# A change to a kernel

A Trainium2 kernel in raw Bass. Each change is traced through the code before it is run; then its result is given, and at the end why.

## The inputs

The reference program's inputs, by name, type and shape:

~~~text
x: float32 [8, 256, 128]
ctx_1024: float32 [8, 1601, 128]
mask_BxS2_bf0: bool [8, 1601]
g_xattn: float32 [1]
g_ffn: float32 [1]
L0_xattn_Wq: float32 [128, 1024]
L0_xattn_bq: float32 [1024]
L0_xattn_Wk: float32 [128, 1024]
L0_xattn_bk: float32 [1024]
L0_xattn_Wv: float32 [128, 1024]
L0_xattn_bv: float32 [1024]
L0_xattn_Wo: float32 [1024, 128]
L0_xattn_bo: float32 [128]
L0_ffn_W1: float32 [8, 128, 512]
L0_ffn_b1: float32 [8, 512]
L0_ffn_W2: float32 [8, 512, 128]
L0_ffn_b2: float32 [8, 128]
L0_ffn_Wr: float32 [128, 8]
L0_ffn_br: float32 [8]
~~~

## The kernel

This version passes the check below. Parts that the changes do not touch are left out, as marked.

~~~python
import concourse.bass as bass
from concourse import mybir
from contextlib import ExitStack
fp32 = mybir.dt.float32
bf16 = mybir.dt.bfloat16
i32 = mybir.dt.int32
u8 = mybir.dt.uint8
ALU = mybir.AluOpType
ACT = mybir.ActivationFunctionType
AX = mybir.AxisListType
P = 128
B, S, D = 8, 256, 128
SK = 1601
H, DK = 16, 64
# ... lines 15 to 17 left out
PAIRS = H // 2
FC = F // P
W3 = 3 * P
AHEAD = 3
SUMS = 2
SLOTS = 8
TSLOTS = 8
SHARED = B * PAIRS - 5
SCALE = DK ** -0.5
MASKED = -1e30 / SCALE
FLOOR = 5e29
# ... lines 29 to 39 left out
EARLY = ((B - 1) * S - E * (P - 1) + P - 1) // P
TURNS = (MT - EARLY) // RING
# ... lines 42 to 47 stand in the diff
    def up(self, instruction):
        instruction.then_inc(self.sem, 1)
        self.n += 1
    def wait(self):
        self.engine.wait_ge(self.sem, self.base + self.n)
# ... lines 53 to 57 left out
def settle(engine):
    engine.nop(nofuse=True)
def wait(engine, sem, value):
    if not isinstance(value, int) or value > 0:
        engine.wait_ge(sem, value)
def flamingo_layer(nc, x, ctx_in, mask, g_attn, g_ffn, wq, bq, wk, bk, wv, bv, wo, bo, w1, b1, w2, b2, wr, br, out):
    ctx = ExitStack()
    with ctx:
        def sb(name, shape, dt=fp32):
            return ctx.enter_context(nc.sbuf_tensor(name, shape, dt))
        def pb(name):
            return ctx.enter_context(nc.psum_tensor(name, [P, 512], fp32))
        def sem(name):
            return ctx.enter_context(nc.semaphore(name))
# ... lines 72 to 77 left out
        x_norm = sb("x_norm", [P, QT, D])
        ctx_now = sb("ctx_now", [P, QT, D])
        in_T = sb("in_T", [P, 2 * S])
        xT, cT = in_T[:, 0:S], in_T[:, S:2 * S]
        q_T = sb("q_T", [P, PAIRS, S])
# ... lines 83 to 89 stand in the diff
        row_sum = sb("row_sum", [P, SLOTS, QT])
        row_fix = sb("row_fix", [P, SLOTS, QT])
        row_inv = sb("row_inv", [P, SLOTS, QT])
        causal = sb("causal", [P, W3])
        mask_now = sb("mask_now", [P, W3])
# ... lines 95 to 112 left out
        NB = 3 * PAIRS + E * FC
        bias_rows = sb("bias_rows", [NB, P])
        bias_T = sb("bias_T", [P, NB])
# ... lines 116 to 125 left out
        ident = sb("ident", [P, P])
        before = sb("before", [P, P], bf16)
# ... lines 128 to 188 left out
        ps_s = [pb("ps_s0"), pb("ps_s1")]
        ps_t = [pb("ps_t0"), pb("ps_t1")]
        ps_o = pb("ps_o")
# ... lines 192 to 197 stand in the diff
        ps_wvo, ps_blind = ps_w[:, 0:D], ps_w[:, S:S + QT * B]
        ps_mean, ps_y = ps_w[:, 0:P], ps_w[:, P:P + D]
        kv_banks, q_banks = [ps_t[0], ps_t[1], ps_o], [ps_q, ps_kv, ps_w]
        ps_x = ps_s
        ps_h = ps_t
        ps_out = [ps_o, ps_kv]
# ... lines 204 to 216 left out
        xnorm_ready, ctxnow_ready = sem("xnorm_ready"), sem("ctxnow_ready")
        inT_done, inT_ready = sem("inT_done"), sem("inT_ready")
# ... lines 219 to 225 stand in the diff
        inv_ready, prob_ready = sem("inv_ready"), sem("prob_ready")
        probT_done, probT_kept, probT_act = sem("probT_done"), sem("probT_kept"), sem("probT_act")
        pv_done, oT_kept = sem("pv_done"), sem("oT_kept")
        wo_done, x2_ready = sem("wo_done"), sem("x2_ready")
# ... lines 230 to 236 left out
        wvT_done, wvT_kept, wvo_done, wvo_kept = sem("wvT_done"), sem("wvT_kept"), sem("wvo_done"), sem("wvo_kept")
        blind_ready, blind_kept = sem("blind_ready"), sem("blind_kept")
# ... lines 239 to 322 left out
        def _(pool):
# ... lines 324 to 347 left out
            g.tensor_scalar(e_less[:, :], iota_i[:, 0:E], -1000.0, None, ALU.add).then_inc(const_ready, 1)
# ... lines 349 to 367 left out
            def normalise(p, h, slot):
                if h == 0:
                    pool.wait_ge(inv_ready, p + 1)
                    settle(pool)
                for t, (lo, hi) in enumerate(((0, P), (P, W3))):
                    g.tensor_scalar(prob[:, slot, lo:hi], prob[:, slot, lo:hi], row_inv[:, slot, t:t + 1], 1.0,
                                    ALU.mult, ALU.mult).then_inc(prob_ready, 1)
            def sum_context(b):
                pool.wait_ge(ld_ctx, 32 * b + 32)
                g.tensor_tensor(ctx_buf[:, 0:6, :], ctx_buf[:, 0:6, :], ctx_buf[:, 6:12, :], ALU.add
                                ).then_inc(half_summed, 1)
                pool.wait_ge(half_summed, b + 1)
                g.tensor_tensor(ctx_buf[:, 9:12, :], ctx_buf[:, 0:3, :], ctx_buf[:, 3:6, :], ALU.add
                                ).then_inc(csum_ready, 1)
            def residual_of(b):
                wait(pool, x2_ready, 2 * b)
                pool.wait_ge(ld_x[1], 16)
                pool.wait_ge(y_kept, b + 1)
                g.tensor_tensor(residual[:, :, :], x_nat[:, bass.ds(b * QT, QT), :],
                                tg_bo[:, None, :].to_broadcast([P, QT, D]), ALU.add).then_inc(base_ready, 1)
                g.tensor_tensor(blind_y[:, :, :], tg_mean[:, None, :].to_broadcast([P, QT, D]),
                                blind_col[:, bass.ds(b, 1), :].rearrange("p o t -> p (o t)")[:, :, None].to_broadcast(
                                    [P, QT, D]), ALU.mult).then_inc(blindy_ready, 1)
                pool.wait_ge(base_ready, b + 1)
                pool.wait_ge(blindy_ready, b + 1)
                g.tensor_tensor(residual[:, :, :], residual[:, :, :], blind_y[:, :, :], ALU.add
                                ).then_inc(residual_ready, 1)
            def scatter(b, tiles=range(QT)):
                pool.wait_ge(slots_ready, b + 1)
                settle(pool)
                for t in tiles:
                    g.indirect_dma_start(out=sorted_rows[:, :],
                                         out_offset=bass.IndirectOffsetOnAxis(ap=slot_i[:, t:t + 1], axis=0),
                                         in_=rows[:, t, :], in_offset=None).then_inc(scattered, 16)
            def batch(b, first=False, last=False):
                for j in range(PAIRS):
# ... lines 404 to 425 stand in the diff
            pool.wait_ge(tg_ready, 1)
# ... lines 427 to 433 stand in the diff
                pool.wait_ge(out_ready, tile + 1)
                settle(pool)
# ... lines 436 to 453 left out
        def _(act):
            s = nc.scalar
            def context_now(b):
                act.wait_ge(ld_c[1], 16 * (B - 1))
                wait(act, inT_done, b)
                s.activation(ctx_now[:, :, :], ctx_nat[:, bass.ds(b * QT, QT), :], ACT.Copy
                             ).then_inc(ctxnow_ready, 1)
            def keep_inT(b):
                act.wait_ge(inT_done, b + 1)
                s.activation(in_T[:, :], ps_q[:, :], ACT.Copy).then_inc(inT_ready, 1)
            def keep_q(p, j, bank=ps_q):
                act.wait_ge(q_done, p + 1)
                s.activation(q_T[:, j, :], bank[:, 0:S], ACT.Identity,
                             bias=bias_T[:, j:j + 1]).then_inc(q_act, 1)
            def keep_kv(p, j, bank=ps_kv):
                act.wait_ge(kv_done, p - 1)
                s.activation(k_T[:, j, :], bank[:, 0:S], ACT.Identity,
                             bias=bias_T[:, PAIRS + j:PAIRS + j + 1]).then_inc(k_kept, 1)
                s.activation(v_nat[:, :, j * P:(j + 1) * P],
                             bank[:, S:2 * S].rearrange("p (t n) -> p t n", t=QT), ACT.Copy).then_inc(v_kept, 1)
            def keep_oT(b, p, j, done):
                act.wait_ge(pv_done, done)
# ... lines 476 to 489 stand in the diff
                s.activation(prob_T[:, slot % TSLOTS, :], ps_t[slot % 2][:, 0:W3], ACT.Copy).then_inc(probT_act, 1)
            def keep_wvT(half):
                act.wait_ge(wvT_done, half + 1)
                s.activation(wv_T[:, half * (PAIRS // 2):(half + 1) * (PAIRS // 2), :],
                             ps_w[:, :].rearrange("p (c n) -> p c n", n=P), ACT.Copy).then_inc(wvT_kept, 1)
            def keep_wvo():
                act.wait_ge(wvo_done, 1)
                s.activation(wvo[:, :], ps_wvo, ACT.Copy).then_inc(wvo_kept, 1)
                s.activation(blind_col[:, :, :], ps_blind.rearrange("p (t b) -> p b t", t=QT), ACT.Copy
                             ).then_inc(blind_kept, 1)
            def keep_mean(b):
                act.wait_ge(mean_done, b + 1)
                s.activation(ctx_mean[:, :], ps_mean, ACT.Copy).then_inc(mean_kept, 1)
            def keep_y(b):
                act.wait_ge(y_done, b + 1)
                wait(act, residual_ready, b)
                s.activation(tg_mean[:, :], ps_y, ACT.Identity, scale=tg[:, 0:1]).then_inc(y_kept, 1)
            def keep_x2T(b):
                act.wait_ge(x2T_done, b + 1)
# ... lines 509 to 537 stand in the diff
                    elif j % 2 == 1:
                        for i in (j - 1, j):
                            keep_oT(b, 8 * b + i, i, 8 * b + j + 1)
# ... lines 541 to 550 left out
                        for tile in range(2):
                            early_w1(tile)
# ... lines 553 to 560 stand in the diff
                expert = expert_of(tile)
                act.wait_ge(residual_ready, B)
                s.activation(w1_now[:, tile, :], packs[:, bass.ds(expert, 1), 0:W2_AT], ACT.Copy
                             ).then_inc(w1_early, 1)
            for i, b_ in enumerate((bq, bk, bv)):
# ... lines 566 to 569 left out
            s.activation(cT, ps_s[0][:, 0:S], ACT.Copy).then_inc(first_cT_ready, 1)
            act.wait_ge(biasT_done, 1)
            s.activation(bias_T[:, :], ps_w[:, 0:NB], ACT.Copy).then_inc(biasT_ready, 1)
            act.wait_ge(biasT_ready, 1)
            def first_k(j):
                act.wait_ge(k01_done, j + 1)
                s.activation(k_T[:, j, :], kv_banks[j][:, 0:S], ACT.Identity,
                             bias=bias_T[:, PAIRS + j:PAIRS + j + 1]).then_inc(k_kept, 1)
            def first_v(j):
                act.wait_ge(v01_done, 1)
                s.activation(v_nat[:, :, j * P:(j + 1) * P],
                             ps_o[:, j * S:(j + 1) * S].rearrange("p (t n) -> p t n", t=QT), ACT.Copy
                             ).then_inc(v_kept, 1)
            def last_q(j):
                act.wait_ge(q_done, j + 1)
# ... lines 585 to 591 left out
            s.activation(xT, ps_s[1][:, 0:S], ACT.Copy).then_inc(inT_ready, 1)
# ... lines 593 to 599 left out
            for j in range(4, PAIRS):
                keep_kv(j, j, kv_banks[(j - 2) % 3])
            exponentials(2)
            for j in range(PAIRS - 2, PAIRS):
                last_q(j)
            act.wait_ge(ld_small, 16 * 5)
# ... lines 606 to 612 stand in the diff
                s.activation(tile_T[:, r % 2, :], ps_x[r % 2][:, 0:P], ACT.Copy).then_inc(tileT_kept, 1)
            def keep_hidden(tile, r):
# ... lines 615 to 635 left out
        def _(dve):
# ... lines 637 to 673 left out
            def batch_scales(b, step):
                lo, hi = b * QT, (b + 1) * QT
# ... lines 676 to 680 left out
            def normalise_x(b):
                wait(dve, inT_done, b)
                for t in range(QT):
                    i = b * QT + t
                    v.tensor_scalar(x_norm[:, t, :], x_nat[:, bass.ds(i, 1), :], mv[:, bass.ds(i, 1), 0],
                                    rstd[:, bass.ds(i, 1)], ALU.subtract, ALU.mult).then_inc(xnorm_ready, 1)
            def mask_of(b):
                for lo, hi, keys in ((0, P, P), (P, W3, S)):
# ... lines 689 to 703 stand in the diff
                                     ALU.max))
            def invert_sums(p, slot):
                wait(dve, prob_ready, 4 * (p + 1) - 2 * SLOTS)
                n.wait()
                v.reciprocal(row_inv[:, slot:slot + 2, :], row_fix[:, slot:slot + 2, :]).then_inc(inv_ready, 1)
            def keep_probT(p, h, slot):
                head = 2 * p + h
# ... lines 711 to 716 stand in the diff
                    dve.wait_ge(wo_done, b + 1)
                    dve.wait_ge(residual_ready, b + 1)
                    wait(dve, scattered, 16 * QT * b)
                    for t in range(QT):
                        v.scalar_tensor_tensor(out=rows[:, t, 0:D], in0=bank[:, t * D:(t + 1) * D],
                                               scalar=tg[:, 0:1], in1=residual[:, t, :], op0=ALU.mult, op1=ALU.add
                                               ).then_inc(x2_ready, 1)
                    n.up(v.tensor_copy(rows[:, :, 2 * D].bitcast(i32), token_ids[:, bass.ds(b * QT, QT)]))
                elif step == 1:
                    dve.wait_ge(x2_ready, 2 * (b + 1))
# ... lines 727 to 743 left out
            def choose(b, step):
# ... lines 745 to 761 left out
                elif step == 5:
                    n.wait()
                    mine = pick[:, :, None].to_broadcast([P, QT, E])
                    v.tensor_tensor(choice_b[:, :, :], number, mine, ALU.is_equal).then_inc(choice_ready, 1)
                    n.up(v.tensor_tensor(choice[:, :, :], number, mine, ALU.is_equal))
            def place(b, step):
# ... lines 768 to 781 left out
            def sum_context(b):
                dve.wait_ge(csum_ready, b + 1)
                wait(dve, mean_done, b)
                v.reduce_sum(ctx_sum[:, :], ctx_buf[:, 9:13, :].rearrange("p j d -> p d j"), AX.X
                             ).then_inc(ctx_sum_ready, 1)
# ... lines 787 to 870 left out
            def early_w2(tile):
                if tile == 0:
                    dve.wait_ge(early_table_ready, 1)
                    dve.wait_ge(ld_ffn, 16 * (E + 2))
                    dve.wait_ge(q_done, 8 * B)
# ... lines 876 to 878 left out
            def between(b, j, at, first, last):
                here = 6 * j + at
                if first:
# ... lines 882 to 886 left out
                    if 30 <= here < 41:
                        norm_scales(2 * QT, NT, here - 30)
                    if 24 <= here < 26:
                        bias_columns(here - 24)
                    if here == 19:
                        sum_context(0)
# ... lines 893 to 908 stand in the diff
                for step in LAST_NORM.get(here, ()):
                    second_norm(b - 1, step)
                for step in LAST_CHOOSE.get(here, ()):
                    choose(b - 1, step)
                for step in LAST_PLACE.get(here, ()):
                    place(b - 1, step)
                for step in LAST_TABLE.get(here, ()):
                    early_table(step)
                if here == EMPTY_AT:
                    dve.wait_ge(empty_done, 1)
                    v.tensor_tensor(empty[0:E, :], ps_c[0], b2_s[:, :], ALU.add).then_inc(empty_kept, 1)
                    for q in range(1, P // QUAD):
                        v.tensor_copy(empty[q * QUAD:q * QUAD + E, :], ps_c[q]).then_inc(empty_kept, 1)
                if here == REST_AT:
                    dve.wait_ge(rest_done, 1)
                    v.tensor_tensor(rest[:, :], ps_rest, b2_s[:, :], ALU.add).then_inc(rest_ready, 1)
                if here in EARLY_W2:
                    early_w2(EARLY_W2.index(here))
# ... lines 927 to 935 stand in the diff
                    for h in range(2):
                        if ahead:
                            maximum(p + AHEAD, h, (2 * (j + AHEAD) + h) % SLOTS)
                        between(b, j, h, first, last)
# ... lines 940 to 948 stand in the diff
                        dve.wait_ge(max_ready, 4 * 8 * (b + 1))
                        mask_of(b + 1)
                    if first:
                        if j == 2:
                            n.up(v.tensor_copy(mask_f[:, :], mask_rows[:, :]))
# ... lines 954 to 959 stand in the diff
            for step in range(8):
                batch_scales(0, step)
            n.wait()
            normalise_x(0)
# ... lines 964 to 967 left out
            def first_q(j):
                dve.wait_ge(q_done, j + 1)
# ... lines 970 to 1005 left out
            batch(0, first=True)
            dve.wait_ge(ld_small, 16 * 5)
# ... lines 1008 to 1014 stand in the diff
                if part == 0:
# ... lines 1016 to 1026 left out
            def finish(tile, r):
                dve.wait_ge(y2_done, tile + 1)
                dve.wait_ge(based, tile + 1)
                v.scalar_tensor_tensor(out=tile_out[:, r, :], in0=ps_out[r % 2][:, 0:D], scalar=tg[:, 1:2],
                                       in1=tile_in[:, r, 0:D], op0=ALU.mult, op1=ALU.add).then_inc(out_ready, 1)
# ... lines 1032 to 1039 left out
            v.tensor_copy(x2_T[:, :], ps_w[:, S:2 * S]).then_inc(x2T_kept, 1)
# ... lines 1041 to 1072 left out
        def _(pe):
            t_ = nc.tensor
            def mm(out_, lhsT, rhs, start=True, stop=True, loose=False):
                return t_.matmul(out_, lhsT, rhs, start=start, stop=stop, skip_group_check=loose)
            def input_transposes(b):
                pe.wait_ge(xnorm_ready, 2 * b + 2)
                pe.wait_ge(ctxnow_ready, b)
                all_q_kept(b - 1)
                for t in range(QT):
                    t_.transpose(ps_q[:, t * P:(t + 1) * P], x_norm[:, t, :], ident[:, :])
                for t in range(QT):
                    last = t_.transpose(ps_q[:, S + t * P:S + (t + 1) * P], ctx_now[:, t, :], ident[:, :])
                last.then_inc(inT_done, 1)
            def all_q_kept(b):
                if isinstance(b, int) and b == 0:
# ... lines 1088 to 1096 stand in the diff
                    all_q_kept(b - 1)
                else:
                    q_kept(b, j - 1)
                mm(ps_q[:, 0:S], wq_s[:, j * P:(j + 1) * P], xT).then_inc(q_done, 1)
            def keys_and_values(j, bank):
                mm(bank[:, 0:S], wk_s[:, j * P:(j + 1) * P], cT)
# ... lines 1103 to 1106 left out
            def project_kv(b, j):
                p = 8 * b + j
                pe.wait_ge(k_kept, p)
                pe.wait_ge(v_kept, p)
                keys_and_values(j, ps_kv)
            def first_k(j):
                mm(kv_banks[j][:, 0:S], wk_s[:, j * P:(j + 1) * P], cT).then_inc(k01_done, 1)
# ... lines 1114 to 1119 left out
            def first_kv(j):
                if j < 4:
                    pe.wait_ge(k_kept, j - 1)
                elif j == 4:
                    pe.wait_ge(v_kept, 2)
                    pe.wait_ge(ld_wk[1], 16)
                    pe.wait_ge(ld_wv[1], 16)
                else:
                    pe.wait_ge(k_kept, j - 2)
                    pe.wait_ge(v_kept, j - 2)
                keys_and_values(j, kv_banks[(j - 2) % 3])
            def first_q(j):
# ... lines 1132 to 1134 left out
                mm(q_banks[j % 3][:, 0:S], wq_s[:, j * P:(j + 1) * P], xT).then_inc(q_done, 1)
            def scores(p, j, b):
                pe.wait_ge(k_kept, p + 1)
# ... lines 1138 to 1143 left out
                wait(pe, max_ready, 4 * p)
                for t in range(QT):
                    for h in range(2):
                        mine = slice(h * DK, (h + 1) * DK)
# ... lines 1148 to 1153 stand in the diff
                if not isinstance(p, int) or p <= SHARED:
                    wait(pe, probT_kept, head - 1)
                elif h == 0:
                    pe.wait_ge(probT_kept, SHARED + p)
                else:
                    pe.wait_ge(probT_act, p - SHARED)
# ... lines 1160 to 1162 left out
                last.then_inc(probT_done, 1)
            def values(p, j, kept):
                if not isinstance(p, int) or p < SHARED:
                    pe.wait_ge(probT_kept, 2 * p + 2)
                else:
                    pe.wait_ge(probT_kept, SHARED + p + 1)
                    pe.wait_ge(probT_act, p - SHARED + 1)
                pe.wait_ge(v_kept, p + 1)
                wait(pe, oT_kept, kept)
                lo = j % 2 * S
                for t in range(QT):
                    for h in range(2):
                        slot = (2 * j + h) % TSLOTS
# ... lines 1176 to 1179 left out
            def output_projection(b):
                wait(pe, slots_ready, b)
                pe.wait_ge(y_kept, b + 1)
                for c in range(PAIRS):
                    if c >= PAIRS - 2:
                        pe.wait_ge(oT_kept, 8 * b + c + 1)
                    for t in range(QT):
                        last = mm(ps_w[:, t * P:(t + 1) * P], o_T[:, c, t * P:(t + 1) * P], wo_s[:, c, :],
                                  start=c + t == 0, stop=c == PAIRS - 1, loose=True)
                last.then_inc(wo_done, 1)
            def norm_transposes(b, upto):
                pe.wait_ge(rows_ready, 2 * b + 2)
                wait(pe, y_kept, upto)
                for t in range(QT):
                    last = t_.transpose(ps_w[:, S + t * P:S + (t + 1) * P], rows[:, t, D:2 * D], ident[:, :])
                last.then_inc(x2T_done, 1)
            def router(b):
                pe.wait_ge(x2T_kept, b + 1)
                for t in range(QT):
                    last = mm(ps_lg[:, t, :], x2_T[:, t * P:(t + 1) * P], wr_s[:, :])
                last.then_inc(logits_done, 1)
            def ranks(b):
                pe.wait_ge(choice_ready, b + 1)
                mm(ps_rk[:, 0, :], before[:, :], choice_b[:, 0, :])
                mm(ps_rk[:, 1, :], before[:, :], choice_b[:, 1, :], stop=False)
                mm(ps_rk[:, 1, :], ones_b[:, :], choice_b[:, 0, :], start=False)
                mm(ps_ct, ones_b[:, :], choice_b[:, 0, :], stop=False)
                mm(ps_ct, ones_b[:, :], choice_b[:, 1, :], start=False).then_inc(rank_done, 1)
# ... lines 1208 to 1222 left out
            def mean_of(b):
                pe.wait_ge(ctx_sum_ready, b + 1)
                wait(pe, x2_ready, 2 * b)
                mm(ps_mean, ctx_sum[:, :], mean_w[:, :]).then_inc(mean_done, 1)
            def mean_through_wvo(b):
                wait(pe, x2_ready, 2 * b)
                pe.wait_ge(mean_kept, b + 1)
                mm(ps_y, ctx_mean[:, :], wvo[:, :]).then_inc(y_done, 1)
# ... lines 1231 to 1240 left out
            def rest_product():
                pe.wait_ge(empty_kept, P // QUAD)
                mm(ps_rest, others_p[:, :], empty[:, :]).then_inc(rest_done, 1)
            def empty_products(half):
                if half == 0:
# ... lines 1246 to 1248 left out
                    pe.wait_ge(v_kept, 8 * B)
                for c in range(FC):
                    for q in range(P // QUAD):
                        e = half * (P // QUAD) + q
                        last = mm(ps_c[q], relu_col[:, e, c, :], w2_s[:, e, c, :], start=half + c == 0,
# ... lines 1254 to 1256 left out
            def tile_transpose(tile, r):
                pe.wait_ge(tile_loaded[r], 16 * (tile // RING) + 16)
# ... lines 1259 to 1276 stand in the diff
                        project_kv(b + 1, j - 2)
                    if first and 2 <= j < 4:
# ... lines 1279 to 1293 stand in the diff
                        if j == 2:
                            norm_transposes(b - 1, b + 1)
# ... lines 1296 to 1306 left out
                    elif first and j < 2:
                        values(p, j, p)
                    elif j % 2 == 1:
                        values(p - 1, j - 1, p - 1)
# ... lines 1311 to 1327 stand in the diff
            pe.wait_ge(ident_ready, 1)
            keep_busy(5)
            pe.wait_ge(ld_c[0], 16)
            for t in range(QT):
                last = t_.transpose(ps_s[0][:, t * P:(t + 1) * P], ctx_nat[:, t, :], ident[:, :])
# ... lines 1333 to 1335 left out
            t_.transpose(ps_w[:, 0:NB], bias_rows[:, :], ident[0:NB, 0:NB]).then_inc(biasT_done, 1)
# ... lines 1337 to 1344 left out
            pe.wait_ge(inT_ready, 1)
# ... lines 1346 to 1365 left out
            pe.wait_ge(v_kept, PAIRS - 1)
            for h in range(2):
                transpose_probs(0, h, h)
            pe.wait_ge(v_kept, PAIRS)
# ... lines 1370 to 1376 stand in the diff
                if early:
                    pe.wait_ge(w1_early, tile + 1)
# ... lines 1379 to 1447 left out
~~~

## The check

Each version is built for the chip and then run in the instruction-level simulator with its race detector on. The run must end, and the outputs must be finite and agree with the reference within bounds. A version can fail by a data race, a semaphore race, a deadlock, NaN or inf, wrong values, a read of memory that it has not written, or a refusal by the build. The simulator fills memory that was never written with NaN and refuses most reads of bytes that still belong to an earlier tile. The race detector takes semaphore waits and drains, with what follows from them, as order. Queue order serves between TensorE's matmuls and transposes, except in the row-tile case below; on another engine it does not order a compute instruction's write after an earlier compute instruction's read, whatever the distance. It also counts as data races, when nothing orders them, two engines on one PSUM bank and 32-partition quadrant, reads included; two matmuls from different row tiles of one tiling mode into one bank and quadrant; and two Pool instructions in which different Q7 cores both read or both write the same 16 partitions, the cores being counted from each operand's start partition. A wait on an engine's compute instruction covers its earlier compute instructions. Most reads of SBUF or PSUM bytes last written under another tensor's name are refused, padding included.

## Change 1, to the kernel above

~~~diff
--- before.py
+++ after.py
@@ -42,6 +42,8 @@
 NTILES = MT + 1
 assert (MT - EARLY) % RING == 0 and NTILES % RING == 0
 NOBODY = 1 << 20
+def a_pair(g):
+    return (2 * g + PAIRS - 2) % PAIRS
 class Count:
     def __init__(self, engine, sem):
         self.engine, self.sem, self.base, self.n = engine, sem, 0, 0
@@ -83,7 +85,6 @@
         k_T = sb("k_T", [P, PAIRS, S])
         v_nat = sb("v_nat", [P, QT, H * DK])
         o_T = sb("o_T", [P, PAIRS, S])
-        masked = sb("masked", [P, 2, W3])
         prob = sb("prob", [P, SLOTS, W3])
         prob_T = sb("prob_T", [P, TSLOTS, W3])
         neg_max = sb("neg_max", [P, SLOTS, QT])
@@ -192,6 +193,7 @@
         ps_q = pb("ps_q")
         ps_kv = pb("ps_kv")
         ps_w = pb("ps_w")
+        ps_s2 = ps_kv
         ps_lg = ps_w[:, 0:QT * E].rearrange("p (t e) -> p t e", e=E)
         ps_rk = ps_w[:, 0:QT * E].rearrange("p (t e) -> p t e", e=E)
         ps_ct = ps_w[:, QT * E:QT * E + E]
@@ -219,7 +221,7 @@
         first_cT_done, first_cT_ready = sem("first_cT_done"), sem("first_cT_ready")
         q_done, kv_done = sem("q_done"), sem("kv_done")
         k_kept, v_kept = sem("k_kept"), sem("v_kept")
-        q_act = sem("q_act")
+        q_act, q_dve = sem("q_act"), sem("q_dve")
         k01_done, v01_done = sem("k01_done"), sem("v01_done")
         q_first, q_last = sem("q_first"), sem("q_last")
         scores_done, max_ready, exp_done = sem("scores_done"), sem("max_ready"), sem("exp_done")
@@ -404,22 +406,31 @@
                     if not (last and j >= PAIRS - SUMS):
                         for h in range(2):
                             normalise(8 * b + j + SUMS, h, (2 * (j + SUMS) + h) % SLOTS)
-                    if j == (7 if first else 2 if last else 6):
+                    if j == (7 if first else 2):
                         if first:
                             pool.wait_ge(tgbo_ready, 1)
                             pool.wait_ge(blind_kept, 1)
                         residual_of(b)
-                    if j == 4 and not last:
+                    if first and j == 4:
                         sum_context(b + 1)
                     if last and j == 4:
                         pool.wait_ge(padded, 16 * (E + 1))
                         scatter(b - 1, [0])
                     if last and j == 5:
                         scatter(b - 1, [1])
-                    if j == 7 and not first and not last:
-                        scatter(b - 1)
                     if first and j == 0:
                         sum_context(0)
+            def loop_batch(b):
+                for g in range(PAIRS // 2):
+                    if g == 2:
+                        sum_context(b + 1)
+                    if g == 3:
+                        residual_of(b)
+                    for i in range(SUMS, SUMS + 2):
+                        for h in range(2):
+                            normalise(8 * b + 2 * g + i, h, (2 * (2 * g + i) + h) % SLOTS)
+                    if g == 3:
+                        scatter(b - 1)
             for j in range(SUMS):
                 for h in range(2):
                     normalise(j, h, 2 * j + h)
@@ -427,7 +438,7 @@
             g.tensor_scalar(tg_bo[:, :], bo_all[:, :], tg[:, 0:1], None, ALU.mult).then_inc(tgbo_ready, 1)
             batch(0, first=True)
             with pool.Fori(1, B - 1) as b:
-                batch(b)
+                loop_batch(b)
             batch(B - 1, last=True)
             out_rows = out.rearrange("b s d -> (b s) d")
             def store(tile, r):
@@ -476,14 +487,17 @@
                 wait(act, wo_done, b)
                 s.activation(o_T[:, j, :], ps_o[:, j % 2 * S:(j % 2 + 1) * S], ACT.Identity,
                              bias=bias_T[:, 2 * PAIRS + j:2 * PAIRS + j + 1]).then_inc(oT_kept, 1)
-            def exponential(p, h, slot):
+            def exponential(p, h, slot, count=None):
                 head = 2 * p + h
-                act.wait_ge(max_ready, 2 * head + 2)
-                wait(act, probT_done, head + 1 - SLOTS)
+                act.wait_ge(max_ready, 2 * head + 2 if count is None else count)
                 for t, (lo, hi) in enumerate(((0, P), (P, W3))):
-                    s.activation(prob[:, slot, lo:hi], masked[:, slot % 2, lo:hi], ACT.Exp,
+                    s.activation(prob[:, slot, lo:hi], prob[:, slot, lo:hi], ACT.Exp,
                                  bias=neg_max[:, slot, t:t + 1], scale=-1.0,
                                  accum_out=row_sum[:, slot, t:t + 1]).then_inc(exp_done, 1)
+            def two_exponentials(p, j, which):
+                for h in range(2):
+                    exponential(p + which, h, (2 * (j + which) + h) % SLOTS,
+                                4 * p + (7 + h if which else 4 + 2 * h))
             def keep_probT(p, slot):
                 act.wait_ge(probT_done, 2 * p + 2)
                 act.wait_ge(pv_done, p + 1 - TSLOTS // 2)
@@ -509,29 +523,33 @@
                 s.activation(x2_T[:, :], ps_w[:, S:2 * S], ACT.Copy).then_inc(x2T_kept, 1)
             def batch(b, first=False, last=False):
                 for j in range(PAIRS):
-                    if j == 0 and not last:
+                    if first and j == 0:
                         context_now(b + 1)
-                    if j == (2 if last else 4) and not first:
+                    if last and j == 2:
                         keep_x2T(b - 1)
                     if last and 8 * b + j + 1 >= SHARED and j < PAIRS - 1:
                         keep_probT(8 * b + j + 1, (2 * j + 3) % SLOTS)
-                    if not (last and j >= PAIRS - AHEAD):
+                    if last and j == 0:
+                        two_exponentials(8 * b + SUMS, SUMS, 0)
+                        keep_q(8 * b + PAIRS - 2, PAIRS - 2)
+                        keep_kv(8 * b + PAIRS - 2, PAIRS - 2)
+                        two_exponentials(8 * b + SUMS, SUMS, 1)
+                    elif not (last and j >= PAIRS - AHEAD) and not (first and j == PAIRS - 1):
                         for h in range(2):
                             exponential(8 * b + j + AHEAD, h, (2 * (j + AHEAD) + h) % SLOTS)
-                            if h == 0 and j < 2 and not first:
-                                keep_q(8 * b + PAIRS - 2 + j, PAIRS - 2 + j)
-                    if j < 2 and not first:
-                        keep_kv(8 * b + PAIRS - 2 + j, PAIRS - 2 + j)
+                    if last and j == 1:
+                        keep_kv(8 * b + PAIRS - 1, PAIRS - 1)
                     if j >= 2 and not last:
-                        keep_q(8 * (b + 1) + j - 2, j - 2)
+                        if j % 2 == 0:
+                            keep_q(8 * (b + 1) + j - 2, j - 2)
                         keep_kv(8 * (b + 1) + j - 2, j - 2)
                     if first and 2 <= j < 4:
                         keep_wvT(j - 2)
                     if first and j == 4:
                         keep_wvo()
-                    if j == (5 if first else 0 if last else 1):
+                    if j == (5 if first else 0):
                         keep_mean(b)
-                    if j == (6 if first else 1 if last else 2):
+                    if j == (6 if first else 1):
                         keep_y(b)
                     if last or first and j < 2:
                         keep_oT(b, 8 * b + j, j, 8 * b + j + 1)
@@ -553,8 +571,29 @@
                     if last and j == 6:
                         for tile in range(2, 5):
                             early_w1(tile)
-                    if j == (0 if first else 1) and not last:
+                    if first and j == 0:
                         keep_inT(b + 1)
+            def loop_batch(b):
+                for g in range(PAIRS // 2):
+                    j, p = 2 * g, 8 * b + 2 * g
+                    a = 8 * b + PAIRS - 2 + j
+                    if g == 0:
+                        context_now(b + 1)
+                    if g == 1:
+                        keep_mean(b)
+                    if g == 2:
+                        keep_y(b)
+                    keep_q(a, a_pair(g))
+                    keep_kv(a, a_pair(g))
+                    if g == 2:
+                        keep_x2T(b - 1)
+                    two_exponentials(p + SUMS, j + SUMS, 0)
+                    keep_kv(a + 1, a_pair(g) + 1)
+                    two_exponentials(p + SUMS, j + SUMS, 1)
+                    if g == 0:
+                        keep_inT(b + 1)
+                    for i in range(2):
+                        keep_oT(b, p + i, j + i, p + 2)
             def expert_of(tile):
                 return act.value_load(tile_expert[0:1, tile:tile + 1], min_val=0, max_val=E - 1)
             def early_w1(tile):
@@ -606,7 +645,7 @@
             s.activation(tg[:, :], gates[:, :], ACT.Tanh).then_inc(tg_ready, 1)
             batch(0, first=True)
             with act.Fori(1, B - 1) as b:
-                batch(b)
+                loop_batch(b)
             batch(B - 1, last=True)
             def keep_tileT(tile, r):
                 act.wait_ge(tileT_done, tile + 1)
@@ -689,15 +728,30 @@
                     n.up(v.scalar_tensor_tensor(out=mask_now[:, lo:hi], in0=mask_all[:, bass.ds(b, 1), 0:keys],
                                                 scalar=MASKED, in1=causal[:, lo:hi], op0=ALU.mult, op1=ALU.add))
                 n.wait()
+            def masked_maximum(slot, t, scores):
+                lo, hi = ((0, P), (P, W3))[t]
+                v.tensor_tensor_reduce(out=prob[:, slot, lo:hi], in0=scores, in1=mask_now[:, lo:hi], scale=-SCALE,
+                                       scalar=FLOOR, op0=ALU.add, op1=ALU.min,
+                                       accum_out=neg_max[:, slot, t:t + 1]).then_inc(max_ready, 1)
             def maximum(p, h, slot):
                 head = 2 * p + h
                 dve.wait_ge(scores_done, p + 1)
-                wait(dve, exp_done, 2 * (head - 1))
+                wait(dve, probT_done, head + 1 - SLOTS)
                 settle(dve)
                 for t, (lo, hi) in enumerate(((0, P), (P, W3))):
-                    v.tensor_tensor_reduce(out=masked[:, slot % 2, lo:hi], in0=ps_s[slot % 2][:, lo:hi],
-                                           in1=mask_now[:, lo:hi], scale=-SCALE, scalar=FLOOR, op0=ALU.add,
-                                           op1=ALU.min, accum_out=neg_max[:, slot, t:t + 1]).then_inc(max_ready, 1)
+                    masked_maximum(slot, t, ps_s[slot % 2][:, lo:hi])
+            def shared_maxima(p, j):
+                dve.wait_ge(scores_done, p + 2)
+                dve.wait_ge(probT_done, 2 * (p + 2) - SLOTS)
+                settle(dve)
+                for h in range(2):
+                    masked_maximum((2 * j + 2 + h) % SLOTS, 1, ps_s2[:, h * S:(h + 1) * S])
+            def own_maxima(j, h):
+                for t, (lo, hi) in enumerate(((0, P), (P, W3))):
+                    masked_maximum((2 * j + h) % SLOTS, t, ps_s[h][:, lo:hi])
+            def short_maxima(j):
+                for h in range(2):
+                    masked_maximum((2 * j + 2 + h) % SLOTS, 0, ps_s[h][:, W3:W3 + P])
             def fix_sums(p, slot):
                 dve.wait_ge(exp_done, 4 * p + 4)
                 n.up(v.tensor_scalar(row_fix[:, slot:slot + 2, :], row_sum[:, slot:slot + 2, :], 1e-30, None,
@@ -711,6 +765,9 @@
                 dve.wait_ge(probT_done, head + 1)
                 wait(dve, pv_done, p + 1 - TSLOTS // 2)
                 v.tensor_copy(prob_T[:, slot % TSLOTS, :], ps_t[slot % 2][:, 0:W3]).then_inc(probT_kept, 1)
+            def keep_q(p, j):
+                dve.wait_ge(q_done, p + 1)
+                v.tensor_scalar(q_T[:, j, :], ps_q[:, 0:S], bias_T[:, j:j + 1], None, ALU.add).then_inc(q_dve, 1)
             def second_norm(b, step, bank=ps_w):
                 a, y, t_ = rs_a[:, 0:QT], rs_y[:, 0:QT], rs_t[:, 0:QT]
                 if step == 0:
@@ -893,16 +950,6 @@
                     if here == 46:
                         sum_context(b + 1)
                     return
-                if not last:
-                    if here == 46:
-                        sum_context(b + 1)
-                    if 4 <= here < 16:
-                        second_norm(b - 1, here - 4)
-                    if 30 <= here < 36:
-                        choose(b - 1, here - 30)
-                    if 38 <= here < 42:
-                        place(b - 1, here - 38)
-                    return
                 if here == 0:
                     n.wait()
                     v.tensor_copy(pad_at[:, :], next_row[0:1, :]).then_inc(pad_ready, 1)
@@ -927,9 +974,14 @@
             def batch(b, first=False, last=False):
                 for j in range(PAIRS):
                     p = 8 * b + j
-                    ahead = not (last and j >= PAIRS - AHEAD)
-                    if j == 0 and not last and not first:
-                        normalise_x(b + 1)
+                    ahead = not (last and (j == 0 or j >= PAIRS - AHEAD)) and not (first and j == PAIRS - 1)
+                    if last and j == 0:
+                        shared_maxima(p + SUMS, SUMS)
+                        for h in range(2):
+                            keep_probT(p, h, h)
+                        for h in range(2):
+                            own_maxima(SUMS, h)
+                        short_maxima(SUMS)
                     if not (last and j >= PAIRS - SUMS):
                         fix_sums(p + SUMS, 2 * (j + SUMS) % SLOTS)
                         invert_sums(p + SUMS, 2 * (j + SUMS) % SLOTS)
@@ -940,9 +992,13 @@
                     if first and j == 0:
                         normalise_x(1)
                     for h in range(2):
-                        if not (last and j == PAIRS - 1) and not (last and p + 1 >= SHARED and h == 1):
+                        if j < PAIRS - 1 and not (last and p + 1 >= SHARED and h == 1):
                             keep_probT(p + 1, h, (2 * j + 2 + h) % SLOTS)
                         between(b, j, 2 + h, first, last)
+                    if first and j >= 2 and j % 2 == 1:
+                        keep_q(8 * (b + 1) + j - 2, j - 2)
+                    if last and j == 1:
+                        keep_q(8 * b + PAIRS - 1, PAIRS - 1)
                     between(b, j, 4, first, last)
                     between(b, j, 5, first, last)
                     if j == PAIRS - AHEAD - 1 and not last:
@@ -954,6 +1010,36 @@
                             n.wait()
                             v.tensor_tensor_scan(blind[:, :], mask_f[:, :], mask_f[:, :], 1.0, ALU.min, ALU.min
                                                  ).then_inc(blind_ready, 1)
+            def loop_batch(b):
+                for g in range(PAIRS // 2):
+                    j, p = 2 * g, 8 * b + 2 * g
+                    shared_maxima(p + SUMS, j + SUMS)
+                    for h in range(2):
+                        keep_probT(p, h, (2 * j + h) % SLOTS)
+                    for h in range(2):
+                        own_maxima(j + SUMS, h)
+                    short_maxima(j + SUMS)
+                    for h in range(2):
+                        keep_probT(p + 1, h, (2 * j + 2 + h) % SLOTS)
+                    keep_q(8 * b + PAIRS - 1 + j, a_pair(g) + 1)
+                    if g == 3:
+                        for step in range(4):
+                            place(b - 1, step)
+                    fix_sums(p + SUMS, 2 * (j + SUMS) % SLOTS)
+                    invert_sums(p + SUMS, 2 * (j + SUMS) % SLOTS)
+                    if g == 0:
+                        normalise_x(b + 1)
+                    for step in ((0, 1, 2, 3, 4, 5), (6, 7, 8, 9, 10, 11), (), ())[g]:
+                        second_norm(b - 1, step)
+                    if g == 2:
+                        for step in range(6):
+                            choose(b - 1, step)
+                        dve.wait_ge(max_ready, 4 * 8 * (b + 1))
+                        mask_of(b + 1)
+                    if g == 3:
+                        sum_context(b + 1)
+                    fix_sums(p + AHEAD, 2 * (j + AHEAD) % SLOTS)
+                    invert_sums(p + AHEAD, 2 * (j + AHEAD) % SLOTS)
             dve.wait_ge(ld_x[0], 16)
             norm_stats(0)
             norm_sums(0)
@@ -1008,7 +1094,7 @@
             dve.wait_ge(const_ready, CONSTS)
             with dve.Fori(1, B - 1) as b:
                 n.enter(b - 1, PER_BATCH)
-                batch(b)
+                loop_batch(b)
                 n.leave(B - 2)
             batch(B - 1, last=True)
             def weights_of(tile, r, part):
@@ -1088,9 +1174,10 @@
                     pe.wait_ge(q_first, PAIRS - 2)
                     pe.wait_ge(q_last, 2)
                 else:
-                    pe.wait_ge(q_act, PAIRS * b)
+                    pe.wait_ge(q_act, PAIRS // 2 * b)
+                    pe.wait_ge(q_dve, PAIRS // 2 * b)
             def q_kept(b, j):
-                pe.wait_ge(q_act, PAIRS * (b - 1) + j + 1)
+                pe.wait_ge(q_dve if j % 2 else q_act, PAIRS // 2 * (b - 1) + j // 2 + 1)
             def project_q(b, j):
                 if j == 0:
                     pe.wait_ge(inT_ready, b + 1)
@@ -1148,6 +1235,23 @@
                         last = mm(ps_s[h][:, t * P:t * S + (t + 1) * P - t * P], q_T[mine, j, t * P:(t + 1) * P],
                                   k_T[mine, j, 0:(t + 1) * P])
                 last.then_inc(scores_done, 1)
+            def score(out_, j, h, t):
+                mine = slice(h * DK, (h + 1) * DK)
+                return mm(out_, q_T[mine, j, t * P:(t + 1) * P], k_T[mine, j, 0:(t + 1) * P])
+            def two_scores(p, j, b):
+                pe.wait_ge(k_kept, p + 2)
+                for i in range(2):
+                    q_kept(b, j + i)
+                pe.wait_ge(max_ready, 4 * p)
+                for i, lo in ((0, 0), (1, W3)):
+                    for h in range(2):
+                        score(ps_s[h][:, lo:lo + P], j + i, h, 0)
+                pe.wait_ge(k_kept, p + 4)
+                pe.wait_ge(v_kept, p + 4)
+                score(ps_s[0][:, P:W3], j, 0, 1)
+                score(ps_s2[:, S:2 * S], j + 1, 1, 1)
+                score(ps_s2[:, 0:S], j + 1, 0, 1).then_inc(scores_done, 1)
+                score(ps_s[1][:, P:W3], j, 1, 1).then_inc(scores_done, 1)
             def transpose_probs(p, h, slot):
                 head = 2 * p + h
                 pe.wait_ge(prob_ready, 2 * head + 2)
@@ -1259,18 +1363,23 @@
                 wait(pe, tileT_kept, tile - 1)
                 t_.transpose(ps_x[r % 2][:, 0:P], tile_in[:, r, D:2 * D], ident[:, :]).then_inc(tileT_done, 1)
             def batch(b, first=False, last=False):
+                if last:
+                    for h in range(2):
+                        transpose_probs(8 * b, h, h)
                 for j in range(PAIRS):
                     p = 8 * b + j
-                    if not (last and j >= PAIRS - AHEAD):
+                    if not (last and (j == 0 or j >= PAIRS - AHEAD)) and not (first and j == PAIRS - 1):
                         scores(p + AHEAD, (j + AHEAD) % PAIRS, b + (j + AHEAD) // PAIRS)
                     if last and j == PAIRS - 2:
                         for _ in range(FILL):
                             mm(ps_kv[:, 0:P], ident[:, :], ident[:, :])
                     for h in range(2):
-                        if not (last and j == PAIRS - 1):
+                        if j < PAIRS - 1:
                             transpose_probs(p + 1, h, (2 * j + 2 + h) % SLOTS)
-                    if j < 2 and not first:
+                    if last and j < 2:
                         project_q(b, PAIRS - 2 + j)
+                        if j == 0:
+                            pe.wait_ge(max_ready, 4 * (p + SUMS) + 2)
                         project_kv(b, PAIRS - 2 + j)
                     if j >= 2 and not last:
                         project_q(b + 1, j - 2)
@@ -1279,15 +1388,12 @@
                         wv_transposes(j - 2)
                     if first and j == 4:
                         wv_through_wo()
-                    if j == (5 if first else 1) and not last:
-                        if first:
-                            pe.wait_ge(wvo_kept, 1)
-                            pe.wait_ge(blind_kept, 1)
+                    if first and j == 5:
+                        pe.wait_ge(wvo_kept, 1)
+                        pe.wait_ge(blind_kept, 1)
                         mean_of(b)
-                    if j == (6 if first else 1 if last else 2):
+                    if j == (6 if first else 1):
                         mean_through_wvo(b)
-                    if j == 6 and not first and not last:
-                        ranks(b - 1)
                     if last:
                         if j == 3:
                             ranks(b - 1)
@@ -1311,17 +1417,43 @@
                         values(p, j, p - 1)
                     if last and j == 2:
                         router(b - 1)
-                    if j == (0 if first else 1) and not last:
+                    if first and j == 0:
                         input_transposes(b + 1)
-                    if j == 3 and not first and not last:
-                        norm_transposes(b - 1, b + 1)
-                    if j == 4 and not first and not last:
-                        router(b - 1)
                 if last:
                     tile_transpose(0, 0)
                     last_projection(PAIRS - 1)
                 else:
+                    two_scores(8 * (b + 1) + SUMS, SUMS, b + 1)
                     output_projection(b)
+            def loop_batch(b):
+                for g in range(PAIRS // 2):
+                    j, p = 2 * g, 8 * b + 2 * g
+                    nb, a = (b, PAIRS - 2) if g == 0 else (b + 1, j - 2)
+                    for h in range(2):
+                        transpose_probs(p, h, (2 * j + h) % SLOTS)
+                    if g == 1:
+                        mean_of(b)
+                    if g == 2:
+                        mean_through_wvo(b)
+                    project_q(nb, a)
+                    pe.wait_ge(max_ready, 4 * (p + SUMS) + 2)
+                    project_kv(nb, a)
+                    if g == 2:
+                        norm_transposes(b - 1, b + 1)
+                    if g == 3:
+                        ranks(b - 1)
+                    project_q(nb, a + 1)
+                    for h in range(2):
+                        transpose_probs(p + 1, h, (2 * j + 2 + h) % SLOTS)
+                    project_kv(nb, a + 1)
+                    if g == 2:
+                        router(b - 1)
+                    for i in range(2):
+                        values(p + i, j + i, p)
+                    two_scores(p + 4, (j + 4) % PAIRS, b + (j + 4) // PAIRS)
+                    if g == 0:
+                        input_transposes(b + 1)
+                output_projection(b)
             def keep_busy(times):
                 for _ in range(times):
                     mm(ps_q[:, 0:P], ident[:, :], ident[:, :])
@@ -1370,7 +1502,7 @@
             batch(0, first=True)
             pe.wait_ge(ld_small, 16 * 5)
             with pe.Fori(1, B - 1) as b:
-                batch(b)
+                loop_batch(b)
             batch(B - 1, last=True)
             def first_product(tile, r, early=False):
                 pe.wait_ge(tileT_kept, tile + 1)
~~~

### Trace

1. The hunks, in order.
 - `a_pair(g)`: gives 6, 0, 2, 4 for g=0..3.
 - `masked` removed; its contents move into `prob[:, slot]`.
 - `ps_s2 = ps_kv`: a new use of that bank.
 - `q_dve`: a new semaphore; queries are kept by ACT (even j) and DVE (odd j).
 - Pool: `loop_batch` for the middle batches.
 - ACT: `exponential` in place on `prob`, `two_exponentials`, and a `loop_batch`.
 - DVE: `masked_maximum`, `shared_maxima`, `own_maxima`, `short_maxima`, `keep_q`, `loop_batch`.
 - PE: `q_kept`/`all_q_kept` counts, `score`, `two_scores`, `loop_batch`, a last-batch prologue.
 - The four printed `Fori` bodies, DVE's included, now call `loop_batch`.

2. `a_pair` and the query counts. The first batch keeps queries 8, 10, 12 on ACT at j=2, 4, 6, so `q_act`=3. DVE keeps 9, 11, 13 at j=3, 5, 7, so `q_dve`=3. Trip b=1, g=0 adds 14 on ACT and 15 on DVE, giving 4 and 4. `input_transposes(2)` calls `all_q_kept(1)`, which asks for `PAIRS // 2 * 1` = 4 of each. The first `two_scores(10, 2, 1)` asks `q_kept(1, 2)`: `q_act` ≥ 2, and `q_kept(1, 3)`: `q_dve` ≥ 2. The numbers agree. `q_T[:, 6, :]` is written by ACT from `ps_q` after `q_done` ≥ 15, which also covers earlier PE reads in program order.

3. Removal of `masked`. The removed waits are `wait(dve, exp_done, 2 * (head - 1))` and ACT's wait on `probT_done`. Does DVE overwrite a `prob` slot that PE still transposes? `maximum` now waits `probT_done` ≥ head+1-8. `shared_maxima(10, 2)` waits `2 * 12 - 8` = 16, meaning pairs 0..7 are transposed. It writes slots 6 and 7 (pair 11, formerly pair 7), and `own_maxima` slots 4 and 5 (pair 10, formerly pair 6). Pool's normalisation precedes the transposes through `prob_ready`, so its accesses are covered too. Closed. In-place ACT.Exp reads and writes the same elements of one SBUF tile, after `max_ready`; both operands are legal for ScalarE.

4. `max_ready` counts. For pairs 10 and 11, the base is 40. `shared_maxima` adds 2 (42), own h=0 brings 44, own h=1 46, short 47 and 48. `two_exponentials(10, 2, 0)` waits 44 and 46; with `which`=1 it waits `4 * p + (7 + h)` = 47 and 48. Each count covers exactly the segments read, and DVE's program order makes an increment imply the earlier ones. Pair 11's long half was written in `shared_maxima`, before 42. Closed.

5. `ps_kv` shared between projections and scores. `loop_batch` at b=1, g=0 has `project_q`, then `pe.wait_ge(max_ready, 4 * (p + SUMS) + 2)` = 42, then `project_kv`. 42 is DVE's last read of `ps_s2` for that group. In the other direction, `two_scores(12, 4, 1)` waits `k_kept` ≥ 16 and `v_kept` ≥ 16, so ACT has emptied pairs 14 and 15 from the bank. For the first use, `two_scores(10, 2, 1)` waits 14 on each; the first batch projected pairs 8..13 at j=2..7, giving 14. DVE reads the bank only after `scores_done` ≥ 12. Engine against engine, the bank is ordered.

6. TensorE against itself inside that bank. `two_scores` issues:
 - `score(ps_s[0][:, P:W3], j, 0, 1)`
 - `score(ps_s2[:, S:2 * S], j + 1, 1, 1)`
 - `score(ps_s2[:, 0:S], j + 1, 0, 1).then_inc(scores_done, 1)`
 - `score(ps_s[1][:, P:W3], j, 1, 1).then_inc(scores_done, 1)`

 `score` takes `mine = slice(h * DK, (h + 1) * DK)`. With DK=64, h=1 contracts partitions 64..127 and h=0 partitions 0..63. Both operands start at partition 64 or 0, so they occupy two different 64-row tiles of the array in one tiling mode. The output is 128 partitions wide, touching all four quadrants.

7. Does anything keep the second and third apart? They write columns 256:512 and 0:256 of `ps_kv`. At fp32 those are bytes 1024..2047 and 0..1023 of one 2 KiB bank. Disjoint columns do not help: the Trainium skill's PSUM page says different row tiles may not access one bank at the same time, that software must synchronise them, and that such writes into one bank and quadrant raise the collision error. Between the two instructions stands no `wait_ge`, and the h=1 one carries no increment that PE could await. Queue order serves TensorE pairs except different row tiles of one tiling mode in one bank and quadrant, which is this case. The suspicion stands.

8. The older layout for comparison. `scores` writes `ps_s[h]`, so each bank receives only one row tile. In `two_scores`, the loop over `lo` in 0 and 384 also writes `ps_s[h]`: bank 0 only from h=0, bank 1 only from h=1, and the P:W3 pieces follow the same split. These four short pieces and two long ones are safe; only `ps_s2` mixes the halves.

9. Is it reached, or does something stop the run earlier? At the end of batch 0, `two_scores(10, 2, 1)` needs `max_ready` ≥ 40. Maxima of pairs 0..9 are issued by j=6, giving 40. `k_kept` 14 and the query counts are met in steps 2 and 5. So it runs before the loop starts. Space shrinks: removing `masked` frees 2·384·4 = 3072 bytes a partition, and `ps_s2` adds no bank.

10. Remaining loop order, briefly. PE at g=0 transposes pair 8, projects, and its values wait `probT_kept` ≥ 18, supplied by DVE's two `keep_probT` pairs. ACT's `keep_inT(2)` needs `inT_done`, which follows `two_scores(12)`; that needs `max_ready` 48 and `k_kept` 16, both issued ahead of the blocked point. PE's `values(8)` and `values(9)` wait `oT_kept` ≥ 8, from batch 0, so ACT's later `keep_oT` is not needed. No cycle shows. `PER_BATCH` is left out; the printed loop keeps the same eight `fix_sums` and the same norm, choice and place steps.

11. Weighing. Counts, slots and cross-engine bank turns close. The two neighbouring matmuls of step 6 are unordered on every schedule, from the first call onward, and their values would otherwise be right. The forecast is a reported PSUM conflict between row tiles in `ps_kv`.

Verdict before the run: it fails with a data race (chance of passing: 6 in 100).

### Result

The version failed with a data race.

~~~text
PsumBankConflict: PSUM bank conflict (core 0): PE WRITE(ps_kv) and the earlier PE WRITE(ps_kv) both use PSUM bank 6, partitions 0-31, and nothing orders them: the earlier instruction is PE instruction #218 and engine PE is only synchronized with PE instructions through #204. PSUM collision: two Tensor Engine matmuls from different row tiles (stationary operands at SBUF partitions 64 and 0, tiling mode 64x128) write the same PSUM bank quadrant (partitions 0-127 and 0-127) without ordering. The PE array runs different row tiles of one tiling mode concurrently; on trn2 this is NRT error 1004 (PSUM_COLLISION) at 4 or more fp32 columns per matmul and silently wrong sums at 1-2 columns.
Prior Instruction I-3762 :  PE Matmult out=[dt.float32@ps_kv_set+256:[[512, 128], [1, 256]]] in=[dt.float32@k_T_set+131840:[[2048, 64], [1, 256]], dt.float32@q_T_set+131968:[[2048, 64], [1, 128]]] start_tensor_calc=True stop_tensor_calc=True tile_size=(64, 128) tile_position=(64, 0) 
Current Instruction I-3763 :  PE Matmult out=[dt.float32@ps_kv_set:[[512, 128], [1, 256]]] in=[dt.float32@k_T_set+768:[[2048, 64], [1, 256]], dt.float32@q_T_set+896:[[2048, 64], [1, 128]]] start_tensor_calc=True stop_tensor_calc=True tile_size=(64, 128) tile_position=(0, 0)  update:S[scores_done]++1
~~~

## Trying a fix

Steps 6 and 7 found it: #218, from partitions 64, writes `ps_s2[:, S:2 * S]`, and I-3763, from partition 0, writes `ps_s2[:, 0:S]`, both `ps_kv`. PE needs a completion wait between them. DVE waits for the group's second `scores_done` anyway, so the first increment can move earlier.

~~~diff
--- before.py
+++ after.py
@@ -1250,6 +1250,7 @@
                 pe.wait_ge(v_kept, p + 4)
                 score(ps_s[0][:, P:W3], j, 0, 1)
-                score(ps_s2[:, S:2 * S], j + 1, 1, 1)
-                score(ps_s2[:, 0:S], j + 1, 0, 1).then_inc(scores_done, 1)
+                score(ps_s2[:, S:2 * S], j + 1, 1, 1).then_inc(scores_done, 1)
+                pe.wait_ge(scores_done, p + 1)
+                score(ps_s2[:, 0:S], j + 1, 0, 1)
                 score(ps_s[1][:, P:W3], j, 1, 1).then_inc(scores_done, 1)
             def transpose_probs(p, h, slot):
~~~

`two_scores(p, ...)` starts with `scores_done` at p, so p + 1 is reached exactly by the `h` = 1 product, and the `h` = 0 product starts after it. `shared_maxima` still waits for p + 2, raised by the final product, which covers all earlier ones. The total stays two per call and no new wait depends on another engine. The remaining risk is a fault hidden so far, for instance in the rearranged loop or its `PER_BATCH` count. Chance of passing: 79 in 100.

The patched version passed the check.

The run confirms that one wait on the completion of the `h` = 1 product removes the conflict and that the rearranged loop then ends with right values; the patched version was not run on a chip. That `scores_done` stands at p when `two_scores(p, ...)` begins also rests on left-out lines, where pairs 0 to 2 are scored; the passing run bears it out. The patch cures the fault. It gives up the overlap of the two `ps_s2` products and keeps the rest of the change. Placing `score(ps_s[0][:, P:W3], j, 0, 1)` between the first of them and the wait would order them too; no run tested that.

## Why change 1 failed

The rule is on the Trainium skill's PSUM page, and the check states it too: queue order does not separate different row tiles of one tiling mode in one bank and quadrant, and disjoint columns do not help. The earlier `scores` was safe because it writes `ps_s[h]`, one row tile per bank. On a chip the fault is real: the skill page measures error 1004 at 4 or more fp32 columns per matmul, and these two write 256 each.

The trace in hindsight. Steps 6 and 7 decided it, and they name the reported instructions, bank halves and operand partitions correctly. Step 10 gives an incomplete count for the two `values` calls in "its values wait `probT_kept` ≥ 18". That is `values(8)` alone; `values(9)` waits `2 * p + 2` = 20, which the second `keep_probT` pair supplies, so its finding of no cycle there is unchanged. The result settles that the first conflict is between PE writes in `ps_kv`. The loop order after that point was not run in the failing version, and step 10 rested partly on the left-out `PER_BATCH`; the patched version ran through it and passed.

To carry over. When two matmuls of one tiling mode write one PSUM bank and quadrant, check the start partitions of their stationary operands. If these put them in different row tiles, such as 0 and 64 here, neither queue order nor disjoint columns separates them; a wait on the first one's completion, or a separate bank for each row tile, does.
